# A change to a kernel

A Trainium2 kernel in Tile for eight cores. Each change is traced through the code before it is run; then its result is given, and at the end why.

## The inputs

From the reference program:

~~~python
kernel_name = 'mk_flamingo_gated_d1_seqx_r4_0f1a32'
~~~

The reference program's inputs, by name, type and shape, before any split over the cores:

~~~text
x: bfloat16 [2, 1024, 256]
ctx_1024: bfloat16 [2, 77, 256]
g_xattn: bfloat16 [1]
g_ffn: bfloat16 [1]
L0_xattn_Wq: bfloat16 [256, 256]
L0_xattn_bq: bfloat16 [256]
L0_xattn_Wk: bfloat16 [256, 256]
L0_xattn_bk: bfloat16 [256]
L0_xattn_Wv: bfloat16 [256, 256]
L0_xattn_bv: bfloat16 [256]
L0_xattn_Wo: bfloat16 [256, 256]
L0_xattn_bo: bfloat16 [256]
L0_ffn_w_gate: bfloat16 [704, 256]
L0_ffn_w_up: bfloat16 [704, 256]
L0_ffn_w_down: bfloat16 [256, 704]
~~~

## The kernel

This version passes the check below.

~~~python
import math
from contextlib import ExitStack
import concourse.bass as bass
import concourse.tile as tile
from concourse import mybir
F32 = mybir.dt.float32
BF = mybir.dt.bfloat16
F16 = mybir.dt.float16
U16 = mybir.dt.uint16
A = mybir.AluOpType
AF = mybir.ActivationFunctionType
AX = mybir.AxisListType
ET = mybir.EngineType
GROUPS = [list(range(8))]
RND = 1.5 * 2.0**32
QS = 2.0**14
def input_shard_spec():
    return {
        "x": ("core_a", ("core_b", "hbm"), None),
        "ctx_1024": ("core_a", None, None),
        "L0_ffn_w_gate": (("core_a", "core_b", "hbm"), None),
        "L0_ffn_w_up": (("core_a", "core_b", "hbm"), None),
        "L0_ffn_w_down": (("core_a", "core_b", "hbm"), None),
    }
def kernel(tc, ins, outs):
    nc = tc.nc
    v, s, g, t, sy = nc.vector, nc.scalar, nc.gpsimd, nc.tensor, nc.sync
    x = ins["x"][:, :, :].rearrange("o (t p) d -> p (o t) d", p=128)
    out = outs[0][:, :, :].flatten().rearrange("(r t p d) -> t p r d", t=2, p=128, d=256)
    lowp = nc.allow_low_precision(reason="bf16 quantization scales")
    GH = [list(range(0, 6)), list(range(6, 12)), list(range(12, 16))]
    GB = [0, 96, 160]
    with (
        tc.tile_pool(name="sb", bufs=1) as P,
        tc.tile_pool(name="w2", bufs=4) as P2,
        tc.tile_pool(name="ps", bufs=1, space=bass.MemoryType.PSUM) as PS,
        lowp,
    ):
        def mm(o, l, r, start=True, stop=True, **kw):
            t.matmul(o, lhsT=l, rhs=r, start=start, stop=stop, **kw)
        def mmx(o, l, r, start=False):
            mm(o, l, r, start=start, stop=True, skip_group_check=True)
        def T(shape, dt, name):
            return PS.tile(shape, dt, name=name, tag="T", bufs=1)
        def M(shape, dt, name):
            return PS.tile(shape, dt, name=name, tag="M", bufs=2)
        def X(shape, dt, name):
            return PS.tile(shape, dt, name=name, tag="X1", bufs=1)
        def B(shape, dt, name):
            return psb[0].tile(shape, dt, name=name, tag="S", bufs=psb[1])
        psb_stack = ExitStack()
        psb = [psb_stack.enter_context(tc.tile_pool(name="psb", bufs=1, space=bass.MemoryType.PSUM)), 2]
        def split_banks():
            psb_stack.close()
            psb[:] = [psb_stack.enter_context(tc.tile_pool(name="psg", bufs=1, space=bass.MemoryType.PSUM)), 4]
        s.preload_act_table_set("natural_log_exp_and_others")
        stack = ExitStack()
        stack.enter_context(tc.manual_schedule(engines={ET.DVE, ET.Activation, ET.PE, ET.SP, ET.Pool}))
        def wload(eng, nm):
            w = P.tile([128, 2, 256], BF, name=nm)
            eng.dma_start(w[:], ins["L0_xattn_" + nm][:, :].rearrange("(k p) d -> p k d", p=128))
            return w
        rows = P.tile([128, 3, 256], BF, name="rows")
        def bload(eng, i, nm):
            eng.dma_start(rows[:, i, :], ins["L0_xattn_" + nm][:].unsqueeze(0).broadcast_to([128, 256]))
        xs = P.tile([128, 2, 256], BF, name="xs")
        ctx = P.tile([128, 256], BF, name="ctx")
        wgu = P.tile([128, 2, 256], BF, name="wgu")
        wd = P.tile([128, 176], BF, name="wd")
        wo = P.tile([128, 3, 256], BF, name="wo")
        woc = P.tile([128, 3, 256], BF, name="woc")
        wom = P.tile([128, 3], F32, name="wom")
        xc = P.tile([128, 2, 256], BF, name="xc")
        gl = P.tile([128, 2], BF, name="gl")
        sy.dma_start(xs[:], x)
        s.dma_start(ctx[:77, :], ins["ctx_1024"][:, :, :].rearrange("o p d -> p (o d)"))
        wk = wload(sy, "Wk")
        bload(sy, 0, "bk")
        wq = wload(sy, "Wq")
        bload(sy, 1, "bq")
        sy.dma_start(wgu[:88, 0, :], ins["L0_ffn_w_gate"][:, :])
        sy.dma_start(wgu[:88, 1, :], ins["L0_ffn_w_up"][:, :])
        wv = wload(sy, "Wv")
        for e in range(2):
            for c in range(2):
                p = 64 * e + 32 * c
                sy.dma_start(wd[p : p + 32, :], ins["L0_ffn_w_down"][:, 352 * c + 176 * e : 352 * c + 176 * e + 176])
        sy.dma_start(wo[:, :2], ins["L0_xattn_Wo"][:, :].rearrange("(k p) d -> p k d", p=128))
        c128 = P.tile([128, 128], BF, name="c128")
        v.memset(c128[:], 1.0 / 128)
        kT = P.tile([128, 3, 77], BF, name="kT")
        v.memset(kT[96:128], 1.0)
        vaug = P.tile([128, 16, 17], BF, name="vaug")
        v.memset(vaug[:, :, 16:17], 1.0)
        neg = P.tile([128, 2], F32, name="neg")
        v.memset(neg[:], -1.0)
        lnk = P.tile([128, 1], F32, name="lnk")
        v.memset(lnk[:], math.log(1e-12 * QS))
        eps = P.tile([128, 1], F32, name="eps")
        v.memset(eps[:], 1e-5)
        kfl = 1e-12 * QS
        half = P.tile([128, 2], F32, name="half")
        v.memset(half[:, 0:1], -0.5)
        v.memset(half[:, 1:2], 0.5)
        ident = P.tile([128, 128], BF, name="ident")
        g.memset(ident[:], 0.0)
        g.affine_select(out=ident[:], in_=ident[:], compare_op=A.not_equal, fill=1.0, base=0, pattern=[[-1, 128]], channel_multiplier=1)
        m6 = P.tile([128, 6, 1], BF, name="m6")
        g.memset(m6[:], 1.0)
        g.affine_select(out=m6[:96], in_=m6[:96], compare_op=A.is_ge, fill=0.0, base=0, pattern=[[-16, 6], [0, 1]], channel_multiplier=1)
        g.affine_select(out=m6[:96], in_=m6[:96], compare_op=A.is_ge, fill=0.0, base=15, pattern=[[16, 6], [0, 1]], channel_multiplier=-1)
        g.affine_select(out=m6[96:128], in_=m6[96:128], compare_op=A.is_equal, fill=0.0, base=0, pattern=[[-1, 6], [0, 1]], channel_multiplier=1)
        ident2 = P.tile([128, 64], BF, name="ident2")
        odz = P.tile([128, 16, 2, 11], BF, name="odz")
        mxp = P.tile([128, 6, 128], BF, name="mxp")
        g.memset(mxp[:], 0.0)
        bload(g, 2, "bv")
        g.dma_start(gl[:, 0:1], ins["g_xattn"][:].unsqueeze(0).broadcast_to([128, 1]))
        g.dma_start(wo[:, 2, :], ins["L0_xattn_bo"][:].unsqueeze(0).broadcast_to([128, 256]))
        g.dma_start(gl[:, 1:2], ins["g_ffn"][:].unsqueeze(0).broadcast_to([128, 1]))
        mask = P.tile([128, 6, 77], BF, name="mask")
        s.copy(mask[:], m6[:].broadcast_to([128, 6, 77]))
        def warm(n):
            wm = B([128, 128], F32, "wm")
            for _ in range(n):
                mm(wm[:], c128[:], c128[:])
        def quant(src_red, src_j, np_, n, nb, guard, tag, qcuts=(0, 16), ocuts=None, eng=None, trail=True, fold=None):
            am = P2.tile([128, n, nb], F32, name="am_" + tag)
            v.tensor_reduce(am[:np_], src_red, axis=AX.X, op=A.max, apply_absolute_value=True)
            yield
            sc = P2.tile([128, n, nb], BF, name="sc_" + tag)
            v.tensor_scalar(sc[:np_], am[:np_], QS / 6.0, guard() if callable(guard) else guard, A.mult, A.max)
            yield
            iv = P2.tile([128, n, nb], BF, name="iv_" + tag)
            v.reciprocal(iv[:np_], sc[:np_])
            yield
            q = P2.tile([128, n, 16, nb], F16, name="q_" + tag)
            qi = P2.tile([128, n, 16, nb], F16, name="qi_" + tag)
            o = P2.tile([128, n, 16, nb], BF, name="o_" + tag)
            js, jo = ([slice(a, b) for a, b in zip(c, c[1:])] for c in (qcuts, ocuts or qcuts))
            for j in js:
                (eng or v).tensor_tensor(q[:np_, :, j], src_j[:, :, j], iv[:np_].unsqueeze(2).broadcast_to([np_, n, j.stop - j.start, nb]), A.mult)
                yield
            for j in js:
                v.tensor_scalar(qi[:np_, :, j].bitcast(U16), q[:np_, :, j].bitcast(U16), RND, -RND, A.add, A.add)
            yield
            for j in jo if fold is None else ():
                v.tensor_tensor(o[:np_, :, j], qi[:np_, :, j], sc[:np_].unsqueeze(2).broadcast_to([np_, n, j.stop - j.start, nb]), A.mult)
            for e in range(2) if fold is not None else ():
                r = slice(64 * e, 64 * e + 64)
                g.tensor_tensor(fold[r, :, e], qi[r, 0], sc[r].broadcast_to([64, 16, nb]), A.mult)
            if trail:
                yield
            return o
        evg = P.tile([128, 8, 4, 88], BF, name="evg")
        evd = P.tile([128, 8, 3, 64], BF, name="evd")
        CH = [slice(117 * k, 117 * k + 118) for k in range(3)]
        mg = P.tile([128, 4, 88], BF, name="mg")
        md = P.tile([128, 3, 64], BF, name="md")
        g.memset(md[96:128], 0.0)
        tg = P.tile([128, 2], F32, name="tg")
        def gu_quant():
            og = yield from quant(wgu[:88].rearrange("p u (b j) -> p u b j", j=16), wgu[:88].rearrange("p u (b j) -> p u j b", j=16), 88, 2, 16, 1e-12 * QS, "g", eng=g)
            yield
            pg = M([128, 4, 88], BF, "pg")
            ogf = og[:88].rearrange("p u j b -> p u (j b)")
            for u in range(2):
                for k in range(2):
                    t.transpose(pg[:, 2 * u + k, :], ogf[:, u, k * 128 : k * 128 + 128], ident[:88, :88])
            yield
            v.tensor_copy(mg[:], pg[:])
        def run(gen, n=99):
            for _ in range(n):
                if next(gen, 0) == 0:
                    return
        def both(a, b):
            la = lb = 1
            while la or lb:
                la = la and next(a, 0) != 0
                lb = lb and next(b, 0) != 0
        def both2(a, b, n):
            for _ in range(n):
                run(a, 1)
                run(b, 1)
        gq = gu_quant()
        mv1 = P.tile([128, 2, 2], F32, name="mv1")
        r1 = P.tile([128, 2, 1], F32, name="r1")
        ln1 = P.tile([128, 2, 1], F32, name="ln1")
        xn = P.tile([128, 2, 256], BF, name="xn")
        xnT = P.tile([128, 2, 256], BF, name="xnT")
        kmask = P.tile([128, 16, 77], BF, name="kmask")
        qT = P.tile([128, 3, 256], BF, name="qT")
        def ln1_act(tt):
            s.activation(ln1[:, tt], mv1[:, tt, 1:2], AF.Ln, bias=eps[:], scale=1.0)
            s.activation(r1[:, tt], ln1[:, tt], AF.Exp, scale=-0.5)
        def make_kmask(eng, gi):
            n, h0 = len(GH[gi]), GH[gi][0]
            eng.tensor_tensor(kmask[:, h0 : h0 + n], kT[:, gi, :].unsqueeze(1).broadcast_to([128, n, 77]), mask[:, 6 - n :], A.mult)
        def k_proj(g0, n, pk):
            for i in range(n):
                ms = slice(GB[g0 + i], GB[g0 + i] + 96)
                for k in range(2):
                    mm(pk[:96, i, :77], wk[:, k, ms], ctxT[:, k, :], start=(k == 0), stop=False)
                mm(pk[:96, i, :77], rows[:, 0, ms], c128[:, :77], start=False)
            s.copy(kT[:96, g0 : g0 + n], pk[:96, :n, :77])
        def x_tr(tt):
            px = M([128, 2, 128], BF, "px")
            for k in range(2):
                t.transpose(px[:, k, :], xn[:, tt, k * 128 : k * 128 + 128], ident[:])
            s.copy(xnT[:, :, tt * 128 : tt * 128 + 128], px[:])
        pqs = {}
        def q_evac(tt):
            s.copy(qT[:96, :, tt * 128 : tt * 128 + 128], pqs[tt][:96])
        def q_proj(tt, g0, n, pq, evac=True):
            ts_ = slice(tt * 128, tt * 128 + 128)
            for i in range(n):
                ms = slice(GB[g0 + i], GB[g0 + i] + 96)
                mm(pq[:96, i], rows[:, 1, ms], c128[:], start=True, stop=False)
                for k in range(2):
                    mm(pq[:96, i], wq[:, k, ms], xnT[:, k, ts_], start=False, stop=(k == 1))
            if evac:
                s.copy(qT[:96, g0 : g0 + n, ts_], pq[:96])
            pqs[tt] = pq
        for tt in range(2):
            st = P2.tile([128, 6], F32, name="st")
            v.bn_stats(st[:], xs[:, tt, :])
            v.bn_aggr(mv1[:, tt, :], st[:])
        warm(20)
        pt = M([128, 2, 128], BF, "pt")
        for k in range(2):
            t.transpose(pt[:, k, :77], ctx[:77, k * 128 : k * 128 + 128], ident[:77, :77])
        warm(6)
        ctxT = P.tile([128, 2, 77], BF, name="ctxT")
        s.copy(ctxT[:], pt[:, :, :77])
        for tt in range(2):
            ln1_act(tt)
            v.tensor_scalar(xc[:, tt, :], xs[:, tt, :], mv1[:, tt, 0:1], None, A.subtract)
            v.tensor_scalar(xn[:, tt, :], xs[:, tt, :], mv1[:, tt, 0:1], r1[:, tt, :], A.subtract, A.mult)
        k_proj(2, 1, M([128, 1, 78], F32, "pk"))
        make_kmask(g, 2)
        k_proj(0, 2, B([128, 2, 78], F32, "pk"))
        make_kmask(v, 0)
        make_kmask(g, 1)
        x_tr(0)
        x_tr(1)
        run(gq, 2)
        q_proj(0, 2, 1, T([128, 1, 128], F32, "pq"))
        q_proj(0, 0, 2, B([128, 2, 128], F32, "pq"))
        def d_quant():
            yield from quant(
                wd[:].rearrange("p (o b j) -> p o b j", o=1, j=16),
                wd[:].rearrange("p (o b j) -> p o j b", o=1, j=16), 128, 1, 11, 1e-12 * QS, "d", fold=odz)
            yield
            pd = B([128, 3, 64], F32, "pd")
            odf = odz[:].rearrange("p j e b -> p (j e b)")
            for k, c in enumerate(CH):
                mm(pd[:118, k, :], odf[:, c], ident2[:])
            yield
            s.activation(md[:118], pd[:118], AF.Copy, scale=tg[:118, 1:2])
            g.memset(md[0:1, 1:3], 0.0)
        def gather(dst, src):
            with tc.collective(replica_groups=GROUPS, shared_outs=[dst], sems=1) as cc:
                n = cc.remote_dma_broadcast_einops(dst, src, remote_sem=cc.sems[0], repeat="R p k f -> S p R k f")
                cc.wait_inc(cc.sems[0], n, acquire=[dst])
        c128g = P.tile([128, 128], BF, name="c128g")
        x1s = []
        def tanh_g():
            eg = P.tile([128, 2], F32, name="eg")
            s.activation(eg[:], gl[:], AF.Exp, scale=2.0)
            ei = P.tile([128, 2], F32, name="ei")
            g.tensor_scalar(eg[:], eg[:], 1.0, 1.0, A.add, A.mult)
            g.tensor_tensor(ei[:], eg[:], neg[:], A.pow)
            g.tensor_scalar(tg[:], ei[:], -2.0, 1.0, A.mult, A.add)
            g.tensor_scalar(c128g[:], c128[:], tg[:, 0:1], 1.0, A.mult, A.mult)
        pvs = []
        def v_proj():
            pv = X([128, 256], F32, "pv")
            for k in range(2):
                mm(pv[:77, :], ctxT[:, k, :], wv[:, k, :], start=(k == 0), stop=False)
            yield
            mm(pv[:77, :], c128[:, :77], rows[:, 2, :], start=False)
            pvs.append(pv)
        def v_evac():
            s.copy(vaug[:77, :, :16], pvs[0][:77, :].rearrange("p (h d) -> p h d", h=16))
        def wo_mean(i):
            if i == 1:
                v.tensor_scalar(woc[:, i, :], wo[:, i, :], -1.0 / 256, 0.0, A.mult, A.add, accum_out=wom[:, i : i + 1])
            else:
                s.activation(woc[:, i, :], wo[:, i, :], AF.Copy, scale=-1.0 / 256, accum_out=wom[:, i : i + 1])
        def centre_wo():
            g.tensor_tensor(woc[:], wo[:], wom[:].unsqueeze(2).broadcast_to([128, 3, 256]), A.add)
        cs = {}
        def c_base(tt, pool):
            cs[tt] = pool([128, 256], F32, "c1" if tt else "c0")
            mmx(cs[tt][:], ident[:], xc[:, tt, :], start=True)
            mmx(cs[tt][:], c128g[:], woc[:, 2, :])
        def x1_all():
            x1 = X([128, 2, 256], F32, "x1")
            x1s.append(x1)
            mmx(x1[:], ident[:], xs[:], start=True)
            mmx(x1[:], c128g[:], wo[:, 2:3, :].broadcast_to([128, 2, 256]))
            yield
            for tt in range(2):
                for k in range(2):
                    mmx(x1[:, tt, :], oT[:, k, tt * 128 : tt * 128 + 128], wo[:, k, :])
        sms, pms, exs, avs, obs, rss = {}, {}, {}, {}, {}, {}
        units = [(0, 2), (0, 0), (0, 1), (1, 0), (1, 1), (1, 2)]
        def att_sm(u):
            tt, gi = units[u]
            ts_, n, h0 = slice(tt * 128, tt * 128 + 128), len(GH[gi]), GH[gi][0]
            sms[u] = M([128, n, 77], F32, "sm")
            mm(sms[u][:], qT[:96, gi, ts_], kmask[:96, h0 : h0 + n, :])
        def att_max(u):
            n = len(GH[units[u][1]])
            v.tensor_reduce(mxp[:, u, 102 - n : 102], sms[u][:], axis=AX.X, op=A.max, negate=True)
        def att_pm(u):
            tt, gi = units[u]
            pm = T([128, 128], BF, "pm")
            t.transpose(pm[:], mxp[:, u, :], ident[:])
            pms[u] = pm
        def att_cp(u):
            tt, gi = units[u]
            pm = pms[u]
            (s.copy if u < 3 else v.tensor_copy)(qT[96:128, gi, tt * 128 : tt * 128 + 128], pm[96:128, :])
        def att_ss(u, then_exp=True):
            tt, gi = units[u]
            ts_, n, h0 = slice(tt * 128, tt * 128 + 128), len(GH[gi]), GH[gi][0]
            ss = B([128, 8, 128], F32, "ss")
            for i in range(n):
                mm(ss[:77, i, :], kmask[:, h0 + i, :], qT[:, gi, ts_])
            exs[u] = ss
            if then_exp:
                att_exp(u)
        def att_exp(u):
            n, ss = len(GH[units[u][1]]), exs[u]
            ex = P2.tile([128, 6, 128], BF, name="ex")
            s.activation(ex[:77, :n], ss[:77, :n], AF.Exp, scale=0.25)
            exs[u] = ex
        def att_c(u):
            tt, gi = units[u]
            n, h0 = len(GH[gi]), GH[gi][0]
            if u == 5:
                av, h1 = M([128, n, 17], F32, "av"), 0
                avs[2] = av
            else:
                if u % 3 == 0:
                    avs[tt] = (T if tt else X)([128, 12 if tt else 16, 17], F32, "av")
                av, h1 = avs[tt], h0
            for i in range(n):
                mm(av[:, h1 + i, :], exs[u][:77, i, :], vaug[:77, h0 + i, :])
        oT = P.tile([128, 2, 256], BF, name="oT")
        def o_rs(i):
            n = (16, 12, 4)[i]
            rss[i] = P2.tile([128, n, 1], F32, name=f"rs{i}")
            v.reciprocal(rss[i][:], avs[i][:, :, 16:17])
        def o_ob(i):
            n, h0 = (16, 12, 4)[i], (0, 0, 12)[i]
            if i < 2:
                obs[i] = P2.tile([128, 16, 16], BF, name="ob")
            v.scalar_tensor_tensor(obs[min(i, 1)][:, h0 : h0 + n], avs[i][:, :, :16], tg[:, 0:1], rss[i][:].broadcast_to([128, n, 16]), A.mult, A.mult)
        def att_x(tt):
            ts_ = slice(tt * 128, tt * 128 + 128)
            po = M([128, 2, 128], BF, "po")
            obf = obs[tt][:].rearrange("p h d -> p (h d)")
            for k in range(2):
                t.transpose(po[:, k, :], obf[:, k * 128 : k * 128 + 128], ident[:])
            yield
            v.tensor_copy(oT[:, :, ts_], po[:])
            yield
            for k in range(2):
                mmx(cs[tt][:], oT[:, k, ts_], woc[:, k, :])
        eout = P.tile([128, 2, 8, 256], BF, name="eout")
        rrs, xqTs, hbs, hTs, hts = {}, {}, {}, {}, {}
        junk = P.tile([128, 256], BF, name="junk")
        def var2(tt):
            ssq = P2.tile([128, 1], F32, name="ssq")
            s.activation(junk[:], cs[tt][:], AF.Square, accum_out=ssq[:])
            rr = P2.tile([128, 2], F32, name="rr")
            if tt == 0:
                lv = P2.tile([128, 1], F32, name="lv")
                s.activation(lv[:], ssq[:], AF.Ln, bias=eps[:], scale=1.0 / 256)
                s.activation(rr[:, 1:2], lv[:], AF.Exp, bias=lnk[:], scale=0.5)
                s.activation(rr[:, 0:1], lv[:], AF.Exp, scale=-0.5)
            else:
                w = P2.tile([128, 1], F32, name="w")
                g.tensor_scalar(w[:], ssq[:], kfl * kfl / 256, kfl * kfl * 1e-5, A.mult, A.add)
                g.tensor_tensor(rr[:, 1:2], w[:], half[:, 1:2], A.pow)
                ws.append(w)
            rrs[tt] = rr
        ws = []
        def scale2():
            rr = rrs[1]
            g.tensor_tensor(rr[:, 0:1], ws[0][:], half[:, 0:1], A.pow)
            g.tensor_scalar(rr[:, 0:1], rr[:, 0:1], kfl, 1.0, A.mult, A.mult)
        def x_quant(tt):
            xq = yield from quant(
                cs[tt][:].rearrange("p (o b j) -> p o b j", o=1, j=16),
                cs[tt][:].rearrange("p (o b j) -> p o j b", o=1, j=16), 128, 1, 16, lambda: rrs[tt][:, 1:2], "x", (0, 8, 16))
            yield
            pxqs = []
            xqf = xq[:].rearrange("p o j b -> p (o j b)")
            for k in range(2):
                pxqs.append(M([128, 128], BF, "pxq"))
                t.transpose(pxqs[k][:], xqf[:, k * 128 : k * 128 + 128], ident[:])
            yield
            xqT = P2.tile([128, 2, 128], BF, name="xqT")
            for k in range(2):
                s.copy(xqT[:, k], pxqs[k][:])
            xqTs[tt] = xqT
        def gate_up(tt, cp):
            gs = []
            for u in range(2):
                gu = B([128, 512], F32, "gu")
                gs.append(gu)
                for k in range(2):
                    mm(gu[:, :352], xqTs[tt][:, k, :], evg[:, 4 * cp : 4 * cp + 4, 2 * u + k, :], start=(k == 0), stop=(k == 1))
            yield
            sg = P2.tile([128, 16, 22], BF, name="sg")
            s.activation(sg[:], gs[0][:, :352].rearrange("p (b j) -> p j b", j=16), AF.Silu, scale=rrs[tt][:, 0:1])
            yield
            up = P2.tile([128, 16, 22], BF, name="up")
            s.activation(up[:], gs[1][:, :352].rearrange("p (b j) -> p j b", j=16), AF.Copy, scale=rrs[tt][:, 0:1])
            hbs[tt, cp] = (sg, up)
        def h_chain(tt, cp):
            sg, up = hbs[tt, cp]
            last = (tt, cp) == (1, 1)
            hb = P2.tile([128, 1, 16, 22], BF, name="hb")
            (g if tt else v).tensor_tensor(hb[:, 0], up[:], sg[:], A.mult)
            yield
            o = yield from quant(hb[:].rearrange("p c j b -> p c b j"), hb[:], 128, 1, 22, 1e-12 * QS, "h", (0, 12, 16) if last else (0, 16), (0, 12, 16) if tt + cp else (0, 16), trail=False)
            of = o[:].rearrange("p c j b -> p (c j b)")
            hT = P2.tile([128, 3, 128], BF, name="hT")
            hTs[tt, cp] = hT
            phs = []
            for k0, k1 in ((0, 1), (1, 2), (2, 3)) if last else ((0, 2), (2, 3)) if tt + cp else ((0, 3),):
                ph = (B if tt + cp else M)([128, k1 - k0, 128], BF, "ph")
                phs.append((ph, k0, k1))
                for k in range(k0, k1):
                    t.transpose(ph[:118, k - k0, :], of[:, CH[k]], ident[:])
            yield
            if tt + cp == 0:
                s.copy(hT[:118, :2], phs[0][0][:118, :2])
                s.copy(hT[:118, 2:], phs[0][0][:118, 2:])
                phs = []
            for ph, k0, k1 in phs:
                (v.tensor_copy if last and k0 != 1 else s.copy)(hT[:118, k0:k1], ph[:118])
            yield
        def down(tt, cp, ks=range(3)):
            for k in ks:
                mmx(x1s[0][:, tt, :], hTs[tt, cp][:118, k], evd[:118, :, k, 32 * cp : 32 * cp + 32])
        CUTS = [[0, 40, 80, 112, 128], [0, 24, 60, 96, 128]]
        PSS = [[slice(a, b) for a, b in zip(c, c[1:])] for c in CUTS]
        def send(cc, tt):
            ot = P2.tile([128, 256], BF, name="ot")
            s.copy(ot[:], x1s[0][:, tt])
            return [cc.remote_dma_broadcast_einops(eout[ps, tt], ot[ps], remote_sem=sem, repeat="R p f -> S p R f") for ps, sem in zip(PSS[tt], cc.sems[4 * tt :])]
        def receive(cc, eng, tt, n, e):
            ps = PSS[tt][e]
            cc.wait_inc(cc.sems[4 * tt + e], n[e], acquire=[eout[ps, tt]])
            eng.dma_start(out[tt][ps], eout[ps, tt])
        dq = d_quant()
        vp, a0, a1 = v_proj(), att_x(0), att_x(1)
        att_sm(0)
        q_proj(1, 0, 3, B([128, 3, 128], F32, "pq"), False)
        att_sm(1)
        tanh_g()
        wo_mean(2)
        att_max(0)
        run(gq, 2)
        att_pm(0)
        q_evac(1)
        att_cp(0)
        wo_mean(0)
        att_sm(2)
        att_max(1)
        run(vp)
        att_ss(0, False)
        att_pm(1)
        att_cp(1)
        att_exp(0)
        att_sm(3)
        att_max(2)
        att_pm(2)
        att_cp(2)
        v_evac()
        att_max(3)
        att_sm(4)
        att_ss(1)
        att_max(4)
        att_pm(3)
        att_cp(3)
        att_sm(5)
        att_ss(2)
        att_max(5)
        att_pm(4)
        att_c(0)
        att_ss(3)
        att_cp(4)
        run(gq, 1)
        wo_mean(1)
        centre_wo()
        g.memset(odz[:], 0.0)
        g.tensor_tensor(ident2[:], ident[:, :64], ident[:, 64:], A.add)
        att_pm(5)
        att_c(1)
        run(gq, 1)
        att_cp(5)
        att_c(2)
        o_rs(0)
        att_ss(4)
        run(gq, 2)
        o_ob(0)
        att_ss(5)
        run(gq)
        gather(evg[:], mg[:])
        run(a0, 1)
        c_base(0, X)
        run(a0, 1)
        run(dq, 1)
        att_c(3)
        att_c(4)
        o_rs(1)
        run(a0)
        var2(0)
        att_c(5)
        q0, q1 = x_quant(0), x_quant(1)
        split_banks()
        s.preload_act_table_set("silu_and_others")
        run(dq, 1)
        warm(8)
        o_rs(2)
        o_ob(1)
        run(q0, 1)
        o_ob(2)
        run(q0, 2)
        run(a1, 1)
        c_base(1, T)
        warm(4)
        run(a1, 1)
        run(a1)
        var2(1)
        run(q0, 4)
        run(dq, 1)
        run(q0, 2)
        run(q1, 1)
        run(q0)
        run(dq, 2)
        run(q1, 1)
        run(dq, 1)
        scale2()
        g00, g01, g10, g11 = (gate_up(tt, cp) for tt in range(2) for cp in range(2))
        run(g00)
        run(g01, 1)
        run(dq, 2)
        hc = {n: h_chain(tt, cp) for n, tt, cp in (("A", 0, 0), ("B", 0, 1), ("C", 1, 0), ("D", 1, 1))}
        run(q1, 4)
        run(hc["A"], 1)
        run(q1, 3)
        run(g01)
        run(dq)
        gather(evd[:], md[:])
        run(q1)
        xa = x1_all()
        run(xa, 1)
        run(g10, 1)
        run(g11, 1)
        run(xa)
        run(g10)
        run(g11)
        for n in "ABABABABABACBDBA":
            run(hc[n], 1)
        down(0, 0)
        for n in "BC":
            run(hc[n], 1)
        down(0, 1)
        with tc.collective(replica_groups=GROUPS, shared_outs=[eout[:]], sems=8) as cc:
            n0 = send(cc, 0)
            warm(10)
            for n in "CCDCDCDCDCDD":
                run(hc[n], 1)
            run(hc["D"], 1)
            down(1, 0)
            run(hc["D"])
            down(1, 1)
            for e in range(3):
                receive(cc, sy, 0, n0, e)
            n1 = send(cc, 1)
            receive(cc, s, 0, n0, 3)
            for e in range(4):
                receive(cc, sy, 1, n1, e)
        stack.close()
        psb_stack.close()
~~~

## The check

Each version is built for the chip and then run in the instruction-level simulator with its race detector on. The run must end, and the outputs must be finite and agree with the reference within bounds. A version can fail by a data race, a semaphore race, a deadlock, NaN or inf, wrong values, a read of memory that it has not written, or a refusal by the build. The simulator fills memory that was never written with NaN and refuses most reads of bytes that still belong to an earlier tile. Tile gives a tile its slot at its first write; tiles of one tag take their slots in the order in which the code first writes them, while other ready work may be reordered; a deadlock over slots is found when the kernel is built. The race detector takes semaphore waits and drains, with what follows from them, as order. Queue order serves between TensorE's matmuls and transposes, except in the row-tile case below; on another engine it does not order a compute instruction's write after an earlier compute instruction's read, whatever the distance. It also counts as data races, when nothing orders them, two engines on one PSUM bank and 32-partition quadrant, reads included; two matmuls from different row tiles of one tiling mode into one bank and quadrant; and two Pool instructions in which different Q7 cores both read or both write the same 16 partitions, the cores being counted from each operand's start partition. A wait on an engine's compute instruction covers its earlier compute instructions. Most reads of SBUF or PSUM bytes last written under another tensor's name are refused, padding included.

## Change 1, to the kernel above

~~~diff
--- before.py
+++ after.py
@@ -290,8 +290,14 @@
         def centre_wo():
             g.tensor_tensor(woc[:], wo[:], wom[:].unsqueeze(2).broadcast_to([128, 3, 256]), A.add)
         cs = {}
+        cw = []
+        def c_eps():
+            cw.append(T([128, 257], F32, "c1"))
+            v.memset(cw[0][:, 256:257], math.sqrt(256e-5))
+            cs[1] = cw[0][:, :256]
         def c_base(tt, pool):
-            cs[tt] = pool([128, 256], F32, "c1" if tt else "c0")
+            if tt == 0:
+                cs[tt] = pool([128, 256], F32, "c0")
             mmx(cs[tt][:], ident[:], xc[:, tt, :], start=True)
             mmx(cs[tt][:], c128g[:], woc[:, 2, :])
         def x1_all():
@@ -371,10 +377,13 @@
                 mmx(cs[tt][:], oT[:, k, ts_], woc[:, k, :])
         eout = P.tile([128, 2, 8, 256], BF, name="eout")
         rrs, xqTs, hbs, hTs, hts = {}, {}, {}, {}, {}
-        junk = P.tile([128, 256], BF, name="junk")
+        junk = P.tile([128, 257], BF, name="junk")
         def var2(tt):
             ssq = P2.tile([128, 1], F32, name="ssq")
-            s.activation(junk[:], cs[tt][:], AF.Square, accum_out=ssq[:])
+            if tt == 0:
+                s.activation(junk[:, :256], cs[tt][:], AF.Square, accum_out=ssq[:])
+            else:
+                s.activation(junk[:], cw[0][:], AF.Square, scale=kfl / 16, accum_out=ssq[:])
             rr = P2.tile([128, 2], F32, name="rr")
             if tt == 0:
                 lv = P2.tile([128, 1], F32, name="lv")
@@ -382,10 +391,8 @@
                 s.activation(rr[:, 1:2], lv[:], AF.Exp, bias=lnk[:], scale=0.5)
                 s.activation(rr[:, 0:1], lv[:], AF.Exp, scale=-0.5)
             else:
-                w = P2.tile([128, 1], F32, name="w")
-                g.tensor_scalar(w[:], ssq[:], kfl * kfl / 256, kfl * kfl * 1e-5, A.mult, A.add)
-                g.tensor_tensor(rr[:, 1:2], w[:], half[:, 1:2], A.pow)
-                ws.append(w)
+                g.tensor_tensor(rr[:, 1:2], ssq[:], half[:, 1:2], A.pow)
+                ws.append(ssq)
             rrs[tt] = rr
         ws = []
         def scale2():
@@ -532,7 +539,9 @@
         o_ob(1)
         run(q0, 1)
         o_ob(2)
-        run(q0, 2)
+        run(q0, 1)
+        c_eps()
+        run(q0, 1)
         run(a1, 1)
         c_base(1, T)
         warm(4)
~~~

### Trace

1. The diff, hunk by hunk.
 - Hunk 1: adds the list `cw` and `c_eps()`, which takes a `T`-tag PSUM tile [128, 257] F32 named `c1`, memsets column 256 on VectorE to `math.sqrt(256e-5)`, and sets `cs[1] = cw[0][:, :256]`. `c_base` now allocates only for `tt == 0`.
 - Hunk 2: `junk` grows from 256 to 257 bf16 columns. `var2(0)` writes `junk[:, :256]`. `var2(1)` reads all of `cw[0]` with `scale=kfl / 16`.
 - Hunk 3: for `tt == 1`, tile `w` and its `g.tensor_scalar` go. The Pool `pow` reads `ssq`, and `ws` holds `ssq`.
 - Hunk 4: `run(q0, 2)` becomes `run(q0, 1)`, `c_eps()`, `run(q0, 1)`.

2. Size of the new PSUM tile. 257 × 4 = 1028 bytes, within one 2048-byte bank. Tag `T` has `bufs=1` and its other tiles (`pq` 512 bytes, `pm` 256, `av` 12 × 17 × 4 = 816) are padded to a bank already. The tag still takes one bank, and T 1 + M 2 + X1 1 + S 4 = 8 after `split_banks()`. `junk` adds 2 bytes of data per partition while `w` with four slots goes, so SBUF does not grow meaningfully.

3. Does the slot of `c1` come free before its first write? The `T` tiles are first written in the order `pq`, `pm` for units 0 to 5, `av` in `att_c(3)`, and now `c1` by the memset. The last readers of that `av` are `o_rs(1)` and `o_ob(1)`; `o_ob(2)` reads `avs[2]`, an `M` tile. Both run on VectorE before `run(q0, 1)`, `o_ob(2)`, `run(q0, 1)`, `c_eps()`. The writers, `att_c(3)` and `att_c(4)`, stand earlier on TensorE and wait for nothing after the memset. So there is no cycle.

4. Can the memset overwrite something that an earlier VectorE read still needs? The `av` tile spans bytes 0 to 815 of the bank; the memset writes bytes 1024 to 1027. The read of `o_ob(1)` is disjoint from it.

5. Does the first matmul into `c1` still follow the reads of `av`? The slot release now falls on the memset, while `mmx(cs[tt][:], ident[:], xc[:, tt, :], start=True)` writes bytes 0 to 1023, disjoint columns of the same bank. Tile orders any two engines on one bank within a tensor, so the matmul waits for the memset. A wait on a VectorE instruction covers the earlier `o_rs(1)` and `o_ob(1)`. That orders the overwrite and also keeps the memset and the matmul from colliding in the bank.

6. Does `start=True` destroy column 256? The Trainium skill page on PSUM states that the first matmul of a group clears written-bits over the whole bank on its quadrants, but not the data, and that bytes it does not write stay readable by ScalarE. All `mmx` calls into `cs[1]` write columns 0 to 255: two in `c_base`, then two in `att_x(1)`. None touches column 256 afterwards, so no add or overwrite can hit it. The constant 0.05060 stays. The page warns about seeding accumulation from VectorE; here nothing accumulates on the seed.

7. Is every byte that `var2(1)` reads written under the name `c1`? Columns 0 to 255 come from the matmuls on all 128 partitions, column 256 from the memset on all 128. `c_eps()` comes before `c_base(1, T)`, before the last `run(a1)` and before `var2(1)`. On ACT the read waits for TensorE's last matmul and for the memset. No unwritten byte remains.

8. Is the VectorE memset legal in PSUM? It is a 4-byte dtype, at byte 1024, a multiple of 4. VectorE may write PSUM with 4-byte elements. The activation input is one [128, 257] pattern within a bank, and its output `junk[:]` has the same shape.

9. Is the arithmetic the same? Old: `w = ssq * kfl²/256 + kfl² * 1e-5`. New: Σ(kfl/16 · x)² + (kfl/16 · √256e-5)² = kfl²/256 · Σx² + kfl²/256 · 0.00256. Since 0.00256/256 = 1e-5, the two agree. Underflow: `kfl` = 1e-12 × 16384 = 1.6384e-8, so kfl/16 = 1.024e-9; squares of unit values are about 1e-18 and the eps term is about 2.7e-21. Both lie far above the fp32 minimum. `junk` in bf16 has the same exponent range and nobody reads it.

10. Do the later uses get the right values? `rr[:, 1:2] = ssq^0.5` is kfl · std, the old floor. `scale2` forms `ws[0]^-0.5 * kfl`, which is 1/std, as before. `ssq` has four slots and two allocations, so it is not recycled before `scale2`. The Pool `pow` reads `ssq` from ACT across engines, and Tile places the wait. The removed `g.tensor_scalar` carried that wait; its successor reads `ssq` directly and now needs it itself, a dependency seen through the tile access.

11. Does `cs[1]` as a slice work where a tile stood? The uses are `cs[tt][:]` and `cs[tt][:].rearrange("p (o b j) -> ...")`, on 256 contiguous columns with row pitch 257. Access patterns are indexed again elsewhere, as in `out[tt][ps]`. 256 = 16 × 16 still splits. `cw[0]` exists before `c_base(1, T)`, and the unused `pool` argument is harmless.

12. Does moving the `q0` step change its generator? One step, then one step, is still two: `am` reduction before `o_ob(2)`, `sc` before the memset. The `q1` reads of `c1` on VectorE and the ACT read of the same bank are within one tensor, so the bank rule orders them.

13. Forecast. The riskiest new access is the ACT read of column 256 after a bank-wide start. It closes by bits being cleared without data, and by the bank ordering that `c1` carries from memset to matmul to read. No fault was found, so the version is expected to pass.

Verdict before the run: it passes the check (chance of passing: 90 in 100).

### Result

The version passed the check.

## Why change 1 passed

A near version deadlocked:

~~~text
concourse.bass_interp.DeadlockException: Deadlock detected!
Tile c1_476 (needed by I-477, InstMemset from kernel.py::296) is waiting for a slot of tag 'T' of pool 'ps' (bufs=1); all of that tag's slots are held by av_440.
If the tiles on a line above must be live at the same time, raise bufs= for their tag or give some of them another tag.
Core 0, ins I-488, InstReciprocal from kernel.py::361 deadlocked waiting for instruction I-477, InstMemset from kernel.py::296 to start in instruction I-488
Core 0, ins I-490, InstTensorScalarPtr from kernel.py::366 deadlocked waiting for instruction I-488, InstReciprocal from kernel.py::361 to start in instruction I-490
[cut]
~~~

From that version to this one:

~~~diff
--- before.py
+++ after.py
@@ -535,5 +535,4 @@
         s.preload_act_table_set("silu_and_others")
         run(dq, 1)
-        c_eps()
         warm(8)
         o_rs(2)
@@ -541,5 +540,7 @@
         run(q0, 1)
         o_ob(2)
-        run(q0, 2)
+        run(q0, 1)
+        c_eps()
+        run(q0, 1)
         run(a1, 1)
         c_base(1, T)
~~~

The fragile point is where `c_eps()` stands on VectorE. Its `v.memset(cw[0][:, 256:257], math.sqrt(256e-5))` is the first write of `c1`, so it takes the single slot of tag `T`. `att_c(3)` gave that slot to `av`, allocated by `(T if tt else X)`; the last reader of that tile is `o_ob(1)`, on VectorE. VectorE is listed in `tc.manual_schedule(...)`, and the message shows its instructions waiting in written order.

In this version `c_eps()` follows `o_ob(1)`, so the release comes before the memset. The near version had it before `warm(8)`, ahead of `o_rs(2)` and `o_ob(1)`. Its message closes the cycle: `c1_476`, needed by I-477, waits for the slot held by `av_440`; the reciprocal I-488 (likely `o_rs(2)`) waits for I-477, and I-490 (likely `o_ob(1)`) waits for I-488. The deciding rule, a slot given at first write, is the check's; the slot count is the code's.

The seed then survives: the Trainium skill's PSUM page says that a group's first matmul clears written-bits over the bank, not data. The `mmx` calls on `cs[1]` write columns 0 to 255, so column 256 keeps the constant. Folding in epsilon is exact algebra: 256e-5 / 256 = 1e-5.

The trace in hindsight. The forecast was right. Step 3 decided it: it placed `o_rs(1)` and `o_ob(1)`, the last readers of the `T`-tag `av`, before `c_eps()` and found no cycle. The near version's deadlock confirms that placing. Steps 6 and 9 closed the value risk; recounted, sqrt(0.00256) is about 0.0506, `kfl / 16` is 1.024e-9, and the epsilon term is about 2.7e-21.

The pass settles in the simulator the doubts over the 257-column read and the slice used as `cs[1]`. A run on the chip was not run.

To carry over. When a change makes a VectorE memset the first write of a PSUM tile in a one-slot tag, check that every reader of the slot's previous tile on that manually ordered engine stands before the memset.
